# Retuned lead and lag distances for input padding and resident-weight splitting in the first-chunk prologue

A Trainium2 kernel in raw Bass, reviewed for correctness before it was run.

## The reference

~~~python
import numpy as np
import jax
import jax.numpy as jnp
def _softmax(x, axis=-1):
    return jax.nn.softmax(x, axis=axis)
def _gelu(x):
    return jax.nn.gelu(x, approximate=True)
def _silu(x):
    return jax.nn.silu(x)
def _sigmoid(x):
    return jax.nn.sigmoid(x)
def _layernorm(x, axis=-1, eps=1e-05):
    m = jnp.mean(x, axis=axis, keepdims=True)
    v = jnp.var(x, axis=axis, keepdims=True)
    return (x - m) / jnp.sqrt(v + eps)
def _scatter_add(tgt, idx, src, axis=0):
    return tgt.at[idx].add(src)
def _segment_sum(src, seg, n):
    return jax.ops.segment_sum(src, seg, n)
kernel_name = 'mk_rec_standalone_d1_rec_r8_8636de'
def setup_inputs(seed: int=0):
    np.random.seed(seed)
    _w = jnp.asarray
    def _rec_inputs():
        import jax
        import jax.numpy as jnp
        _rk = jax.random.key(seed)
        r_bottom_output = -0.000185639 + 0.999941 * jax.random.normal(jax.random.fold_in(_rk, 1), (2048, 27, 128), jnp.float32)
        return r_bottom_output
    r_bottom_output = _rec_inputs()
    def _L0_rec_setup():
        import jax, jax.numpy as jnp
        import numpy as np
        BATCH, NUM_INPUTS, EMB = (4096, 27, 128)
        TOP_SIZES = [1024, 1024, 512, 256, 1]
        INPUT_DIMS = NUM_INPUTS * (NUM_INPUTS - 1) // 2 + EMB + 1
        _TRIL_R, _TRIL_C = np.tril_indices(NUM_INPUTS, k=-1)
        key = jax.random.key(seed)
        ks = jax.random.split(key, 12)
        inp = {'bottom_output': jax.random.normal(ks[0], (BATCH, NUM_INPUTS, EMB), jnp.float32)}
        dims = [INPUT_DIMS] + TOP_SIZES
        for i in range(5):
            fan_in, fan_out = (dims[i], dims[i + 1])
            W = jax.random.normal(ks[1 + 2 * i], (fan_out, fan_in), jnp.float32) * np.sqrt(2.0 / (fan_in + fan_out))
            b = jax.random.normal(ks[2 + 2 * i], (fan_out,), jnp.float32) * np.sqrt(1.0 / fan_out)
            if i == 0:
                W = W.at[:, -1].set(0.0)
            inp[f'W{i}'] = W
            inp[f'b{i}'] = b
        return inp
    _L0_rec_all = _L0_rec_setup()
    _L0_rec_in = {k: v for k, v in _L0_rec_all.items() if k in ('W0', 'b0', 'W1', 'b1', 'W2', 'b2', 'W3', 'b3', 'W4', 'b4')}
    del _L0_rec_all
    return {'r_bottom_output': r_bottom_output, 'L0_rec_W0': _L0_rec_in['W0'], 'L0_rec_b0': _L0_rec_in['b0'], 'L0_rec_W1': _L0_rec_in['W1'], 'L0_rec_b1': _L0_rec_in['b1'], 'L0_rec_W2': _L0_rec_in['W2'], 'L0_rec_b2': _L0_rec_in['b2'], 'L0_rec_W3': _L0_rec_in['W3'], 'L0_rec_b3': _L0_rec_in['b3'], 'L0_rec_W4': _L0_rec_in['W4'], 'L0_rec_b4': _L0_rec_in['b4']}
def reference(r_bottom_output, L0_rec_W0, L0_rec_b0, L0_rec_W1, L0_rec_b1, L0_rec_W2, L0_rec_b2, L0_rec_W3, L0_rec_b3, L0_rec_W4, L0_rec_b4):
    import jax
    import jax.numpy as jnp
    def _L0_rec_ref(bottom_output, W0, b0, W1, b1, W2, b2, W3, b3, W4, b4):
        import jax, jax.numpy as jnp
        import numpy as np
        BATCH, NUM_INPUTS, EMB = (4096, 27, 128)
        TOP_SIZES = [1024, 1024, 512, 256, 1]
        INPUT_DIMS = NUM_INPUTS * (NUM_INPUTS - 1) // 2 + EMB + 1
        _TRIL_R, _TRIL_C = np.tril_indices(NUM_INPUTS, k=-1)
        b = bottom_output.shape[0]
        bottom_mlp_output = bottom_output[:, 0, :]
        interaction = jnp.einsum('bnd,bmd->bnm', bottom_output, bottom_output)
        interaction_flat = interaction[:, _TRIL_R, _TRIL_C]
        zero_pad = jnp.zeros((b, 1), bottom_output.dtype)
        x = jnp.concatenate([bottom_mlp_output, interaction_flat, zero_pad], axis=1)
        x = jax.nn.relu(x @ W0.T + b0)
        x = jax.nn.relu(x @ W1.T + b1)
        x = jax.nn.relu(x @ W2.T + b2)
        x = jax.nn.relu(x @ W3.T + b3)
        return x @ W4.T + b4
    y = _L0_rec_ref(r_bottom_output, L0_rec_W0, L0_rec_b0, L0_rec_W1, L0_rec_b1, L0_rec_W2, L0_rec_b2, L0_rec_W3, L0_rec_b3, L0_rec_W4, L0_rec_b4)
    return y
_drawn_inputs = setup_inputs
def setup_inputs(seed=0):
    import zlib
    import numpy as np
    out = dict(_drawn_inputs(seed))
    spreads = {}
    factors = {'L0_rec_b0': 8.0, 'L0_rec_b1': 8.0, 'L0_rec_b2': 4.431}
    for name, (base, spread) in spreads.items():
        noise = np.random.default_rng([zlib.crc32(name.encode()), seed]).standard_normal(out[name].shape)
        drawn = base * np.exp(spread * noise) if base else spread * noise
        out[name] = jnp.asarray(drawn.astype(out[name].dtype))
    for name, factor in factors.items():
        out[name] = (out[name] * factor).astype(out[name].dtype)
    return out
~~~

## The kernel before

This version passed the check below.

~~~python
import numpy as np
import concourse.bass as bass
from concourse import mybir
from contextlib import ExitStack
BATCH, INPUTS, EMB = 2048, 27, 128
SIZES = [1024, 1024, 512, 256]
P = 128
CHUNK = 512
CHUNKS = BATCH // CHUNK
SUB = 128
SUBS = CHUNK // SUB
GROUP = 4
QUAD = P // GROUP
SLICE_GROUPS = 8
HALF_GROUPS = SLICE_GROUPS // 2
SCOLS = SLICE_GROUPS * GROUP * INPUTS
BANK = 512
SLICES_SUB = SUB // (GROUP * SLICE_GROUPS)
SLICES = SUBS * SLICES_SUB
HALVES = 2 * SLICES
APART = (INPUTS - 1) // 2
PAIR_TILES = 3
M_TILE = INPUTS // PAIR_TILES
PAIRS_TILE = M_TILE * APART
KT0 = 1 + PAIR_TILES
ZERO_ROW = PAIRS_TILE
XSLOTS = 4
KT1, KT2, KT3 = SIZES[0] // P, SIZES[1] // P, SIZES[2] // P
MT0, MT1, MT2, MT3 = (s // P for s in SIZES)
TILES = MT0 + MT1 + MT2 + MT3
LOAD = 1024
W0_LOADS = KT0
W2_LOADS = KT2 * SIZES[2] // LOAD
REST = W2_LOADS + 1
assert SIZES[0] == KT1 * P == KT3 * SIZES[3] == LOAD and MT1 % 2 == 0 and SLICES % XSLOTS == 0
def pair_features():
    rows = np.full((KT0, P), -1)
    rows[0] = np.arange(EMB)
    for t in range(PAIR_TILES):
        for i in range(PAIRS_TILE):
            m, k = M_TILE * t + i // APART, 1 + i % APART
            flat = (INPUTS + 1) * m + k
            if m == INPUTS - 1:
                r, c = k - 1, k + APART
            else:
                r, c = flat // INPUTS, flat % INPUTS
            hi, lo = max(r, c), min(r, c)
            rows[1 + t, i] = EMB + hi * (hi - 1) // 2 + lo
    rows[KT0 - 1, ZERO_ROW] = EMB + INPUTS * (INPUTS - 1) // 2
    return rows
def rec_program(nc, x_t, x0_t, w0, w1, w2, w3, w4, biases, b4, out):
    f32, f32r = mybir.dt.float32, mybir.dt.float32r
    ALU = mybir.AluOpType
    ACT = mybir.ActivationFunctionType
    ctx = ExitStack()
    with ctx:
        def sb(name, shape, dt=f32):
            return ctx.enter_context(nc.sbuf_tensor(name, shape, dt))
        def sem(name):
            return ctx.enter_context(nc.semaphore(name))
        with nc.sbuf_tensor("w0raw", [P, KT0, SIZES[0]], f32) as w0raw, \
                nc.sbuf_tensor("w2raw", [P, KT2 * SIZES[2]], f32) as w2raw, \
                nc.sbuf_tensor("w3raw", [P, KT3 * SIZES[3]], f32) as w3raw:
            pass
        w0l, w2l = sb("w0l", [P, KT0, SIZES[0]], f32r), sb("w2l", [P, KT2 * SIZES[2]], f32r)
        w3l = sb("w3l", [P, KT3 * SIZES[3]], f32r)
        w0h, w2h = sb("w0h", [P, KT0, SIZES[0]], f32r), sb("w2h", [P, KT2 * SIZES[2]], f32r)
        w3h = sb("w3h", [P, KT3 * SIZES[3]], f32r)
        w1h, w1l = sb("w1h", [P, 2, KT1 * P], f32r), sb("w1l", [P, 2, KT1 * P], f32r)
        w4raw = sb("w4raw", [P, MT3, 1])
        w4s = sb("w4s", [P, MT3, 2], f32r)
        stage = sb("stage", [P, 2, LOAD])
        bias = sb("bias", [P, MT0 + MT1 + MT2 + MT3])
        bias4 = sb("bias4", [P, 1])
        ident = sb("ident", [P, P])
        xraw = sb("xraw", [P, XSLOTS, SCOLS])
        with nc.sbuf_tensor("xpad", [P, 2 * XSLOTS, SLICE_GROUPS * GROUP, QUAD], f32) as xpad:
            pass
        xs = sb("xs", [P, XSLOTS, 2, SLICE_GROUPS * GROUP, QUAD], f32r)
        x0raw = sb("x0raw", [P, CHUNK])
        grams2 = sb("grams2", [P, 2, SLICE_GROUPS, 2, INPUTS])
        grams = sb("grams", [P, SUB // GROUP, INPUTS])
        turned = sb("turned", [P, INPUTS, QUAD])
        sums = sb("sums", [P, INPUTS * INPUTS + APART])
        pairs = sb("pairs", [P, PAIR_TILES * PAIRS_TILE])
        featH, featL = sb("featH", [P, KT0, CHUNK], f32r), sb("featL", [P, KT0, CHUNK], f32r)
        h1h, h1l = sb("h1h", [P, MT0, CHUNK], f32r), sb("h1l", [P, MT0, CHUNK], f32r)
        h2h, h2l = sb("h2h", [P, 2, CHUNK], f32r), sb("h2l", [P, 2, CHUNK], f32r)
        act_out = sb("act_out", [P, 2, CHUNK])
        ysum = sb("ysum", [P, SUBS])
        y = sb("y", [P, CHUNKS * SUBS])
        H3 = MT0 - MT2
        work = ctx.enter_context(nc.psum_tensor("work", [P, 2, BANK], f32))
        acc = ctx.enter_context(nc.psum_tensor("acc", [P, 4, BANK], f32))
        gps = ctx.enter_context(nc.psum_tensor("gps", [P, 2, BANK], f32))
        small_in = sem("small_in")
        w0_in, w23_in = [sem(f"w0_in{n}") for n in range(W0_LOADS)], [sem(f"w23_in{n}") for n in range(REST)]
        w_in = [sem(f"w_in{i}") for i in range(2)]
        x_in = [sem(f"x_in{i}") for i in range(XSLOTS)]
        x0_in = sem("x0_in")
        ident_zero, ident_done, zero_done = sem("ident_zero"), sem("ident_done"), sem("zero_done")
        xpads_zero, pads_done = sem("xpads_zero"), sem("pads_done")
        w0_hi, w0_done = sem("w0_hi"), sem("w0_done")
        w_hi, w_done = sem("w_hi"), sem("w_done")
        w4_hi, w4_done = sem("w4_hi"), sem("w4_done")
        xpad_done = sem("xpad_done")
        xh_done, xl_done = sem("xh_done"), sem("xl_done")
        gram_done, grams_out, half_sums = sem("gram_done"), sem("grams_out"), sem("half_sums")
        turned_done, sums_done, pairs_done = sem("turned_done"), sem("sums_done"), sem("pairs_done")
        pairs_t, pairs_hi, pairs_lo = sem("pairs_t"), sem("pairs_hi"), sem("pairs_lo")
        dense_hi, dense_done = sem("dense_hi"), sem("dense_done")
        left_done, left_relu, left_hi, left_split = sem("left_done"), sem("left_relu"), sem("left_hi"), sem("left_split")
        tile_done, relu_done, hi_done, split_done = sem("tile_done"), sem("relu_done"), sem("hi_done"), sem("split_done")
        logits_done, ysum_done, y_done, out_done = sem("logits_done"), sem("ysum_done"), sem("y_done"), sem("out_done")
        def ge(eng, s, value):
            if not (isinstance(value, int) and value <= 0):
                eng.wait_ge(s, value)
        def at_first(c):
            return isinstance(c, int) and c == 0
        def by_sample(buf, p):
            return buf[:, p % XSLOTS, :].rearrange("p (b n) -> p b n", n=INPUTS)
        def w23(n):
            if n == W2_LOADS:
                return w3raw[:, :], w3h[:, :], w3l[:, :]
            cols = slice(n * LOAD, (n + 1) * LOAD)
            return w2raw[:, cols], w2h[:, cols], w2l[:, cols]
        def parts(g, p):
            return SLICES * (g - 1) + p + 1
        def staged(c, m):
            return 16 * (MT1 // 2 * c + m // 2 + 1)
        EARLY = 2
        def nth(c, layer, m, more=True):
            if layer == 0 and m < EARLY:
                return m if at_first(c) else TILES * c + (m - EARLY if m == 0 else m)
            first = {0: 0, 1: MT0, 2: MT0 + MT1, 3: MT0 + MT1 + MT2 + (1 if more else 0)}
            return TILES * c + first[layer] + m
        def slot(layer, m, more=True):
            return nth(0, layer, m, more) % 2 if (layer, m) != (0, 1) else 1
        FIRST_HALF = MT0 // 2
        places = [(0, 1), (0, 5)]
        for m in range(1, MT1 - 1):
            places += [(m, k) for k in ([0, 2, 6, KT1] if m % 2 == 0 else [0, 3, 6, KT1])]
        places += [(MT1 - 1, 0), (MT1 - 1, 3)]
        IN_L1 = {place: MT0 - FIRST_HALF + h for h, place in enumerate(places)}
        TURNS = {(2, 4): 0, (4, 4): 1, (6, 4): 2, (MT1 - 1, KT1): 3}
        assert MT0 - FIRST_HALF + len(places) == HALVES and len(TURNS) == SUBS
        def before(place):
            return (MT0 - FIRST_HALF + sum(p < place for p in IN_L1), sum(p < place for p in TURNS))
        LEFT, RIGHT = slice(0, CHUNK // 2), slice(CHUNK // 2, CHUNK)
        W0_AFTER = [1, 3, 5, 7]
        W23_AFTER = [11, 12, 13, 14, 15]
        HI_BEHIND = 2
        PAD_AHEAD = 3
        TRANSPOSE_AT = SLICES_SUB + 2
        LEFT_AT = 2 * SLICES_SUB + 3
        LEFT_AFTER = SLICES - LEFT_AT
        def columns(c):
            return RIGHT if at_first(c) else slice(0, CHUNK)
        def ahead(m):
            return range(2 * m + XSLOTS + 1, min(2 * m + XSLOTS + 3, SLICES))
        def pair_bank(first):
            return acc[:, 2, :] if first else gps[:, 0, :]
        def first_banks(p):
            return acc[:, 0:2, :] if p % 2 else gps[:, :, :]
        def first_grams(s):
            return grams2[:, :, :, :, :].rearrange("p a g t n -> p (a g t) n") if s % 2 else grams[:, :, :]
        block = ctx.enter_context(nc.Block())
        def interleave(on_half, on_turn, on_tile, after_tile):
            for m in range(EARLY, MT0):
                on_tile(0, m)
                if m >= FIRST_HALF:
                    on_half(m - FIRST_HALF)
            for m in range(MT1):
                for k in range(KT1 + 1):
                    if (m, k) in IN_L1:
                        on_half(IN_L1[m, k])
                    if (m, k) in TURNS:
                        on_turn(TURNS[m, k])
                    if k == KT1 - 1:
                        on_tile(1, m)
                after_tile(m)
        @block.sync
        def _(sp):
            def load_x(g, p):
                n = SLICES * g + p
                if isinstance(g, int) and n < SLICES + XSLOTS:
                    ge(sp, xpad_done, n - XSLOTS + 1)
                elif p < XSLOTS:
                    sp.wait_ge(gram_done, 2 * (n - XSLOTS + 1))
                else:
                    sp.wait_ge(xl_done, parts(g, p - XSLOTS))
                sp.dma_start(xraw[:, p % XSLOTS, :], x_t[n, :, :]).then_inc(x_in[p % XSLOTS], 16)
            def load_x0(g):
                ge(sp, dense_done, g)
                sp.dma_start(x0raw[:, :], x0_t[g, :, :]).then_inc(x0_in, 16)
            def load_w1(c, m):
                if not (at_first(c) and m < 2):
                    sp.wait_ge(w_done, REST + MT1 * c + m - 1)
                sp.dma_start(stage[:, m % 2, :], w1[m, :, :]).then_inc(w_in[m % 2], 16)
            load_x(0, 0)
            sp.dma_start(w4raw[:, :, :], w4).then_inc(small_in, 16)
            sp.dma_start(bias[:, :], biases).then_inc(small_in, 16)
            sp.dma_start(bias4[:, :], b4.to_broadcast([P, 1])).then_inc(small_in, 16)
            for p in range(1, SLICES):
                load_x(0, p)
                if p in W0_AFTER:
                    n = W0_AFTER.index(p)
                    sp.dma_start(w0raw[:, n, :], w0[n, :, :]).then_inc(w0_in[n], 16)
                if p == W0_AFTER[-1] + 1:
                    load_x0(0)
                if p in W23_AFTER:
                    n = W23_AFTER.index(p)
                    sp.dma_start(w23(n)[0], w2[n, :, :] if n < W2_LOADS else w3).then_inc(w23_in[n], 16)
            def body(c, more):
                if more:
                    load_x0(c + 1)
                    for p in range(XSLOTS):
                        load_x(c + 1, p)
                load_w1(c, 0)
                load_w1(c, 1)
                if more:
                    load_x(c + 1, XSLOTS)
                for m in range(MT1):
                    for p in ahead(m) if more else []:
                        load_x(c + 1, p)
                    if m + 2 < MT1:
                        load_w1(c, m + 2)
            body(0, True)
            with sp.Fori(1, CHUNKS - 1) as c:
                body(c, True)
            body(CHUNKS - 1, False)
            sp.wait_ge(y_done, CHUNKS)
            sp.dma_start(out, y[:, :]).then_inc(out_done, 16)
            sp.wait_ge(out_done, 16)
        @block.gpsimd
        def _(pool):
            pool.memset(ident[:, :], 0.0).then_inc(ident_zero, 1)
            pool.wait_ge(ident_zero, 1)
            pool.affine_select(out=ident[:, :], in_=ident[:, :], compare_op=ALU.not_equal, fill=1.0, base=0,
                               pattern=[[-1, P]], channel_multiplier=1).then_inc(ident_done, 1)
            def input_lo(g, p):
                n = SLICES * g + p
                pool.wait_ge(xh_done, parts(g, p))
                ge(pool, gram_done, 2 * (n - XSLOTS + 1))
                pool.tensor_tensor(xs[:, p % XSLOTS, 1, :, 0:INPUTS], by_sample(xraw, p),
                                   xs[:, p % XSLOTS, 0, :, 0:INPUTS].bitcast(f32), ALU.subtract).then_inc(xl_done, 1)
            def w1_lo(c, m):
                pool.wait_ge(w_hi, REST + MT1 * c + m + 1)
                pool.tensor_tensor(w1l[:, m % 2, :], stage[:, m % 2, :], w1h[:, m % 2, :].bitcast(f32),
                                   ALU.subtract).then_inc(w_done, 1)
            for n in range(W0_LOADS):
                pool.wait_ge(w0_hi, n + 1)
                pool.tensor_tensor(w0l[:, n, :], w0raw[:, n, :], w0h[:, n, :].bitcast(f32), ALU.subtract)\
                    .then_inc(w0_done, 1)
            def w23_lo(n):
                raw, hi, lo = w23(n)
                pool.wait_ge(w_hi, n + 1)
                pool.tensor_tensor(lo, raw, hi.bitcast(f32), ALU.subtract).then_inc(w_done, 1)
            for n in range(REST - 1):
                w23_lo(n)
            pool.wait_ge(gram_done, 2 * SLICES)
            for i in range(XSLOTS):
                pool.memset(xs[:, i, :, :, INPUTS:].bitcast(f32), 0.0).then_inc(pads_done, 1)
            input_lo(1, 0)
            input_lo(1, 1)
            w23_lo(REST - 1)
            input_lo(1, 2)
            def body(c, more):
                if more and not at_first(c):
                    for p in range(XSLOTS - 1):
                        input_lo(c + 1, p)
                w1_lo(c, 0)
                w1_lo(c, 1)
                if more:
                    input_lo(c + 1, XSLOTS - 1)
                    input_lo(c + 1, XSLOTS)
                for m in range(MT1):
                    for p in ahead(m) if more else []:
                        input_lo(c + 1, p)
                    if m + 2 < MT1:
                        w1_lo(c, m + 2)
            body(0, True)
            with pool.Fori(1, CHUNKS - 1) as c:
                body(c, True)
            body(CHUNKS - 1, False)
        @block.scalar
        def _(act):
            def grams_from_psum(g, h):
                n = HALVES * g + h
                act.wait_ge(gram_done, n + 1)
                if h % 2 == 0 and h >= 4:
                    act.wait_ge(half_sums, SLICES * (g - 1) + h // 2 - 1)
                at = h % 2 * HALF_GROUPS
                for q in range(GROUP):
                    rows = slice(q * QUAD, (q + 1) * QUAD)
                    src = gps[rows].rearrange("p b (g t c) -> p (b g) t c", t=2, c=P)
                    last = act.activation(grams2[rows, h // 2 % 2, at:at + HALF_GROUPS, :, :],
                                          src[:, :, :, q * QUAD:q * QUAD + INPUTS], ACT.Copy)
                last.then_inc(grams_out, 1)
            def first_from_psum(p):
                act.wait_ge(gram_done, 2 * (p + 1))
                s = p // SLICES_SUB
                if p % SLICES_SUB == 0:
                    ge(act, turned_done, s - 1)
                at = p % SLICES_SUB * SLICE_GROUPS
                for q in range(GROUP):
                    rows = slice(q * QUAD, (q + 1) * QUAD)
                    src = first_banks(p)[rows, :, 0:HALF_GROUPS * GROUP * INPUTS]
                    src = src.rearrange("p b (g c) -> p b g c", c=GROUP * INPUTS)
                    dst = first_grams(s)[rows, at:at + SLICE_GROUPS, :].rearrange("p (b g) n -> p b g n", b=2)
                    last = act.activation(dst, src[:, :, :, q * INPUTS:(q + 1) * INPUTS], ACT.Copy)
                last.then_inc(grams_out, 2)
            def pairs_hi_part(g, s, first=False):
                act.wait_ge(pairs_t, SUBS * g + s + 1)
                dst = featH[0:PAIRS_TILE, 1:KT0, s * SUB:(s + 1) * SUB]
                src = pair_bank(first)[0:PAIRS_TILE, 0:PAIR_TILES * SUB].rearrange("p (t b) -> p t b", b=SUB)
                act.activation(dst, src, ACT.Copy).then_inc(pairs_hi, 1)
            def relu(c, layer, m, bank, more=True):
                n, row = nth(c, layer, m, more), [0, MT0, MT0 + MT1, MT0 + MT1 + MT2][layer] + m
                act.wait_ge(tile_done, n + 1)
                ge(act, split_done, n - 1)
                cols = columns(c) if layer == 0 else slice(0, CHUNK)
                act.activation(act_out[:, slot(layer, m, more), cols], bank[:, cols], ACT.Relu,
                               bias=bias[:, row:row + 1]).then_inc(relu_done, 1)
            def relu_left(m):
                act.wait_ge(left_done, m + 1)
                ge(act, left_split, m - 1)
                act.activation(act_out[:, m % 2, LEFT], work[:, m % 2, LEFT], ACT.Relu, bias=bias[:, m:m + 1])\
                   .then_inc(left_relu, 1)
            def w0_hi_part(n):
                act.wait_ge(w0_in[n], 16)
                act.activation(w0h[:, n, :], w0raw[:, n, :], ACT.Copy).then_inc(w0_hi, 1)
            def w23_hi(n):
                act.wait_ge(w23_in[n], 16)
                raw, hi, _ = w23(n)
                act.activation(hi, raw, ACT.Copy).then_inc(w_hi, 1)
            def w1_hi(c, m):
                act.wait_ge(w_in[m % 2], staged(c, m))
                act.wait_ge(tile_done, nth(c, 1, m - 2) + 1 if m >= 2 else nth(c, 0, EARLY) + 1)
                act.activation(w1h[:, m % 2, :], stage[:, m % 2, :], ACT.Copy).then_inc(w_hi, 1)
            act.wait_ge(small_in, 48)
            act.activation(w4s[:, :, 0:1], w4raw[:, :, :], ACT.Copy).then_inc(w4_hi, 1)
            act.wait_ge(zero_done, 2)
            for p in range(SLICES):
                first_from_psum(p)
                if p >= TRANSPOSE_AT and (p - TRANSPOSE_AT) % SLICES_SUB == 0:
                    pairs_hi_part(0, (p - TRANSPOSE_AT) // SLICES_SUB, True)
                if p - HI_BEHIND in W0_AFTER:
                    w0_hi_part(W0_AFTER.index(p - HI_BEHIND))
                if p >= LEFT_AT:
                    relu_left(p - LEFT_AT)
                if p - HI_BEHIND in W23_AFTER:
                    w23_hi(W23_AFTER.index(p - HI_BEHIND))
            w23_hi(REST - 2)
            for m in range(LEFT_AFTER, MT0 - 1):
                relu_left(m)
            pairs_hi_part(0, SUBS - 1, True)
            relu_left(MT0 - 1)
            w23_hi(REST - 1)
            def body(c, more):
                def on_half(h):
                    if more:
                        grams_from_psum(c + 1, h)
                def on_turn(s):
                    if more:
                        pairs_hi_part(c + 1, s)
                def on_tile(layer, m):
                    relu(c, layer, m, work[:, m % 2, :])
                    if layer == 0 and m < EARLY + 2:
                        w1_hi(c, m - EARLY)
                def after_tile(m):
                    if m + 2 < MT1:
                        w1_hi(c, m + 2)
                interleave(on_half, on_turn, on_tile, after_tile)
                for m in range(MT2):
                    relu(c, 2, m, acc[:, m, :])
                if more:
                    relu(c + 1, 0, 0, work[:, 0, :])
                for m in range(MT3):
                    relu(c, 3, m, acc[:, m, :], more)
                if more:
                    relu(c + 1, 0, 1, work[:, 1, :])
            for m in range(EARLY):
                relu(0, 0, m, work[:, m, :])
            body(0, True)
            with act.Fori(1, CHUNKS - 1) as c:
                body(c, True)
            body(CHUNKS - 1, False)
        @block.vector
        def _(dve):
            for i in range(XSLOTS):
                dve.memset(xpad[:, 2 * i:2 * i + 2, :, INPUTS:], 0.0).then_inc(xpads_zero, 1)
            def input_hi(g, p):
                n = SLICES * g + p
                dve.wait_ge(x_in[p % XSLOTS], 16 * (SLICES // XSLOTS * g + p // XSLOTS + 1))
                ge(dve, gram_done, 2 * (n - XSLOTS + 1))
                dve.tensor_copy(xs[:, p % XSLOTS, 0, :, 0:INPUTS], by_sample(xraw, p)).then_inc(xh_done, 1)
            def dense_parts(g):
                dve.wait_ge(x0_in, 16 * (g + 1))
                dve.tensor_copy(featH[:, 0, :], x0raw[:, :]).then_inc(dense_hi, 1)
                dve.wait_ge(dense_hi, g + 1)
                dve.tensor_tensor(featL[:, 0, :], x0raw[:, :], featH[:, 0, :].bitcast(f32), ALU.subtract)\
                   .then_inc(dense_done, 1)
            def half_sum(g, p):
                n = SLICES * g + p
                dve.wait_ge(grams_out, 2 * (n + 1))
                ge(dve, turned_done, SUBS * g + p // SLICES_SUB)
                at = p % SLICES_SUB * SLICE_GROUPS
                dve.scalar_tensor_tensor(out=grams[:, at:at + SLICE_GROUPS, :], in0=grams2[:, p % 2, :, 0, :],
                                         scalar=0.5, in1=grams2[:, p % 2, :, 1, :], op0=ALU.mult, op1=ALU.add)\
                   .then_inc(half_sums, 1)
            def choose_pairs(n):
                dve.wait_ge(sums_done, 2 * (n + 1))
                ge(dve, pairs_t, n)
                v = sums[:, 1:1 + APART]
                once = bass.AP(v.tensor, v.offset, [v.ap[0], (INPUTS + 1, INPUTS), (1, APART)])
                dve.tensor_copy(pairs[:, :].rearrange("p (m k) -> p m k", k=APART), once).then_inc(pairs_done, 1)
            def first_pairs(s):
                dve.wait_ge(grams_out, 2 * SLICES_SUB * (s + 1))
                ge(dve, sums_done, 2 * s)
                dve.transpose(turned[:, :, :], first_grams(s).rearrange("p g m -> p m g")).then_inc(turned_done, 1)
                dve.wait_ge(turned_done, s + 1)
                ge(dve, pairs_done, s)
                dve.tensor_copy(sums[:, 0:INPUTS * INPUTS].rearrange("p (i j) -> p i j", j=INPUTS),
                                turned[:, :, 0:INPUTS]).then_inc(sums_done, 1)
                v = turned[:, 0, 0:APART]
                above = bass.AP(v.tensor, v.offset + APART + 1, [v.ap[0], (QUAD + 1, APART)])
                dve.tensor_copy(sums[:, INPUTS * INPUTS:], above).then_inc(sums_done, 1)
                choose_pairs(s)
            def pair_products(g, s):
                n = SUBS * g + s
                dve.wait_ge(half_sums, SLICES_SUB * (n + 1 - SUBS))
                dve.wait_ge(sums_done, 2 * n)
                dve.transpose(turned[:, :, :], grams[:, :, :].rearrange("p g m -> p m g")).then_inc(turned_done, 1)
                dve.wait_ge(turned_done, n + 1)
                dve.wait_ge(pairs_done, n)
                full = turned[:, :, 0:INPUTS]
                dve.tensor_tensor(sums[:, 0:INPUTS * INPUTS].rearrange("p (i j) -> p i j", j=INPUTS),
                                  full, full.rearrange("p i j -> p j i"), ALU.add).then_inc(sums_done, 1)
                v = turned[:, 0, 0:APART]
                above = bass.AP(v.tensor, v.offset + APART + 1, [v.ap[0], (QUAD + 1, APART)])
                below = bass.AP(v.tensor, v.offset + QUAD * (APART + 1), [v.ap[0], (QUAD + 1, APART)])
                dve.tensor_tensor(sums[:, INPUTS * INPUTS:], above, below, ALU.add).then_inc(sums_done, 1)
                choose_pairs(n)
            def half_point(g, h):
                p = h // 2
                if h % 2 == 0:
                    if p + XSLOTS - 1 < SLICES:
                        input_hi(g, p + XSLOTS - 1)
                else:
                    half_sum(g, p)
                    if p % SLICES_SUB == SLICES_SUB - 1:
                        pair_products(g, p // SLICES_SUB)
            def pairs_lo_part(g, s, first=False):
                dve.wait_ge(pairs_hi, SUBS * g + s + 1)
                at = slice(s * SUB, (s + 1) * SUB)
                src = pair_bank(first)[0:PAIRS_TILE, 0:PAIR_TILES * SUB].rearrange("p (t b) -> p t b", b=SUB)
                dve.tensor_tensor(featL[0:PAIRS_TILE, 1:KT0, at], src, featH[0:PAIRS_TILE, 1:KT0, at].bitcast(f32),
                                  ALU.subtract).then_inc(pairs_lo, 1)
            def split(c, layer, m, hi, lo, more=True):
                n, cols = nth(c, layer, m, more), columns(c) if layer == 0 else slice(0, CHUNK)
                full, hi, lo = act_out[:, slot(layer, m, more), cols], hi[:, cols], lo[:, cols]
                dve.wait_ge(relu_done, n + 1)
                dve.tensor_copy(hi, full).then_inc(hi_done, 1)
                dve.wait_ge(hi_done, n + 1)
                dve.tensor_tensor(lo, full, hi.bitcast(f32), ALU.subtract).then_inc(split_done, 1)
            def split_left(m):
                full, hi, lo = act_out[:, m % 2, LEFT], h1h[:, m, LEFT], h1l[:, m, LEFT]
                dve.wait_ge(left_relu, m + 1)
                dve.tensor_copy(hi, full).then_inc(left_hi, 1)
                dve.wait_ge(left_hi, m + 1)
                dve.tensor_tensor(lo, full, hi.bitcast(f32), ALU.subtract).then_inc(left_split, 1)
            def pad_input(p):
                dve.wait_ge(x_in[p % XSLOTS], 16 * (p // XSLOTS + 1))
                ge(dve, gram_done, 2 * (p - 2 * XSLOTS + 1))
                dve.tensor_copy(xpad[:, p % (2 * XSLOTS), :, 0:INPUTS], by_sample(xraw, p)).then_inc(xpad_done, 1)
            dve.memset(featH[:, KT0 - 1, :].bitcast(f32), 0.0).then_inc(zero_done, 1)
            dve.memset(featL[:, KT0 - 1, :].bitcast(f32), 0.0).then_inc(zero_done, 1)
            dve.wait_ge(zero_done, 2)
            dve.wait_ge(xpads_zero, XSLOTS)
            for p in range(PAD_AHEAD):
                pad_input(p)
            dve.wait_ge(w4_hi, 1)
            dve.tensor_tensor(w4s[:, :, 1:2], w4raw[:, :, :], w4s[:, :, 0:1].bitcast(f32), ALU.subtract)\
               .then_inc(w4_done, 1)
            for p in range(SLICES):
                if p > TRANSPOSE_AT and (p - TRANSPOSE_AT) % SLICES_SUB == 1:
                    pairs_lo_part(0, (p - TRANSPOSE_AT) // SLICES_SUB, True)
                if p > LEFT_AT:
                    split_left(p - LEFT_AT - 1)
                if p + PAD_AHEAD < SLICES:
                    pad_input(p + PAD_AHEAD)
                if p >= SLICES_SUB and p % SLICES_SUB == 0:
                    first_pairs(p // SLICES_SUB - 1)
                if p == LEFT_AT - 2:
                    dense_parts(0)
            first_pairs(SUBS - 1)
            for m in range(LEFT_AFTER - 1, MT0 - 2):
                split_left(m)
            pairs_lo_part(0, SUBS - 1, True)
            for m in range(MT0 - 2, MT0):
                split_left(m)
            for p in range(XSLOTS - 1):
                input_hi(1, p)
            def body(c, more):
                def on_half(h):
                    if more:
                        half_point(c + 1, h)
                def on_turn(s):
                    if more:
                        pairs_lo_part(c + 1, s)
                def on_tile(layer, m):
                    if layer == 0:
                        split(c, 0, m, h1h[:, m, :], h1l[:, m, :])
                        if more and m < EARLY + XSLOTS - 1 and not at_first(c):
                            input_hi(c + 1, m - EARLY)
                    else:
                        split(c, 1, m, h2h[:, m % 2, :], h2l[:, m % 2, :])
                def after_tile(m):
                    if more and m == 0:
                        dense_parts(c + 1)
                interleave(on_half, on_turn, on_tile, after_tile)
                for m in range(MT2):
                    split(c, 2, m, h1h[:, H3 + m, :], h1l[:, H3 + m, :])
                if more:
                    split(c + 1, 0, 0, h1h[:, 0, :], h1l[:, 0, :])
                for m in range(MT3):
                    split(c, 3, m, h2h[:, m, :], h2l[:, m, :], more)
                if more:
                    split(c + 1, 0, 1, h1h[:, 1, :], h1l[:, 1, :])
                dve.wait_ge(logits_done, c + 1)
                dve.tensor_reduce(ysum[:, :], acc[:, 3, 0:2 * SUBS].rearrange("p (s t) -> p s t", t=2),
                                  mybir.AxisListType.X, ALU.add).then_inc(ysum_done, 1)
                dve.wait_ge(ysum_done, c + 1)
                at = slice(c * SUBS, (c + 1) * SUBS) if isinstance(c, int) else bass.ts(c, SUBS)
                dve.tensor_scalar(y[:, at], ysum[:, :], bias4[:, 0:1], None, ALU.add).then_inc(y_done, 1)
            for m in range(EARLY):
                split(0, 0, m, h1h[:, m, :], h1l[:, m, :])
            body(0, True)
            with dve.Fori(1, CHUNKS - 1) as c:
                body(c, True)
            body(CHUNKS - 1, False)
        @block.tensor
        def _(pe):
            def product(dst, wh, wl, ah, al, start, stop):
                pe.matmul(dst, wl, ah, start=start, stop=False)
                pe.matmul(dst, wh, ah, start=False, stop=False)
                return pe.matmul(dst, wh, al, start=False, stop=stop)
            def first_gram(p):
                pe.wait_ge(xpad_done, p + 1)
                ge(pe, grams_out, 2 * (p - 1))
                for k in range(SLICE_GROUPS):
                    four = xpad[:, p % (2 * XSLOTS), k * GROUP:(k + 1) * GROUP, :]
                    at = k % HALF_GROUPS * GROUP * INPUTS
                    last = pe.matmul(first_banks(p)[:, k // HALF_GROUPS, at:at + GROUP * INPUTS],
                                     four.rearrange("p b n -> p (b n)"), four[:, :, 0:INPUTS], start=True, stop=True)
                last.then_inc(gram_done, 2)
            def gram_half(g, h, turned_before):
                n, p = HALVES * g + h, h // 2
                pe.wait_ge(xh_done, parts(g, p))
                pe.wait_ge(xl_done, parts(g, p))
                pe.wait_ge(grams_out, n)
                pe.wait_ge(pairs_lo, SUBS * g + turned_before)
                for j in range(HALF_GROUPS):
                    k = h % 2 * HALF_GROUPS + j
                    four = slice(k * GROUP, (k + 1) * GROUP)
                    last = pe.matmul(gps[:, j // 2, j % 2 * 2 * P:(j % 2 + 1) * 2 * P],
                                     xs[:, p % XSLOTS, 0, four, :].rearrange("p b n -> p (b n)"),
                                     xs[:, p % XSLOTS, :, four, :].rearrange("p t b n -> p t (b n)"),
                                     start=True, stop=True)
                last.then_inc(gram_done, 1)
            def transpose_pairs(g, s, halves_before, first=False):
                pe.wait_ge(pairs_done, SUBS * g + s + 1)
                if first:
                    ge(pe, pairs_lo, s)
                else:
                    pe.wait_ge(grams_out, HALVES * g + halves_before)
                for t in range(PAIR_TILES):
                    last = pe.transpose(pair_bank(first)[0:PAIRS_TILE, t * SUB:(t + 1) * SUB],
                                        pairs[:, t * PAIRS_TILE:(t + 1) * PAIRS_TILE], ident[:, :])
                last.then_inc(pairs_t, 1)
            def layer0_products(m, samples):
                cols = slice(m * P, (m + 1) * P)
                for k in range(KT0):
                    rows = slice(0, P if k == 0 else PAIRS_TILE if k < KT0 - 1 else ZERO_ROW + 1)
                    last = product(work[:, m % 2, samples], w0h[rows, k, cols], w0l[rows, k, cols],
                                   featH[rows, k, samples], featL[rows, k, samples], k == 0, k == KT0 - 1)
                return last
            def layer0_left(m):
                if m == 0:
                    pe.wait_ge(w0_done, W0_LOADS)
                    pe.wait_ge(dense_done, 1)
                    pe.wait_ge(pairs_lo, SUBS // 2)
                ge(pe, left_relu, m - 1)
                layer0_products(m, LEFT).then_inc(left_done, 1)
            def layer0(c, m):
                if m == 0:
                    pe.wait_ge(dense_done, c + 1)
                    pe.wait_ge(pairs_lo, SUBS * (c + 1))
                if at_first(c) and m < EARLY:
                    pe.wait_ge(left_relu, MT0 - 1 + m)
                if m >= EARLY:
                    pe.wait_ge(relu_done, nth(c, 0, m) - 1)
                layer0_products(m, columns(c)).then_inc(tile_done, 1)
            def layer1(c, m, k):
                if k == 0:
                    pe.wait_ge(w_done, REST + MT1 * c + m + 1)
                    pe.wait_ge(relu_done, nth(c, 1, m) - 1)
                if m == 0 and at_first(c):
                    pe.wait_ge(left_split, k + 1)
                if m == 0:
                    pe.wait_ge(split_done, nth(c, 0, max(k, EARLY)) + (k >= EARLY))
                cols = slice(k * P, (k + 1) * P)
                last = product(work[:, m % 2, :], w1h[:, m % 2, cols], w1l[:, m % 2, cols],
                               h1h[:, k, :], h1l[:, k, :], k == 0, k == KT1 - 1)
                if k == KT1 - 1:
                    last.then_inc(tile_done, 1)
            def layer2(c, k, ms):
                pe.wait_ge(split_done, nth(c, 1, k) + 1)
                for m in ms:
                    cols = slice(k * SIZES[2] + m * P, k * SIZES[2] + (m + 1) * P)
                    last = product(acc[:, m, :], w2h[:, cols], w2l[:, cols], h2h[:, k % 2, :], h2l[:, k % 2, :],
                                   k == 0, k == KT2 - 1)
                    if k == KT2 - 1:
                        last.then_inc(tile_done, 1)
            def layer3(c, m):
                for k in range(KT3):
                    if m == 0:
                        pe.wait_ge(split_done, nth(c, 2, k) + 1)
                    cols = slice(k * SIZES[3] + m * P, k * SIZES[3] + (m + 1) * P)
                    last = product(acc[:, m, :], w3h[:, cols], w3l[:, cols], h1h[:, H3 + k, :], h1l[:, H3 + k, :],
                                   k == 0, k == KT3 - 1)
                last.then_inc(tile_done, 1)
            def layer4(c, more):
                pe.wait_ge(w4_done, 1)
                pe.wait_ge(split_done, nth(c, 3, MT3 - 1, more) + 1)
                for s in range(SUBS):
                    for k in range(MT3):
                        at = slice(s * SUB, (s + 1) * SUB)
                        dst = acc[:, 3, 2 * s:2 * s + 2]
                        pe.matmul(dst, h2h[:, k, at], w4s[:, k, :], start=k == 0, stop=False)
                        last = pe.matmul(dst, h2l[:, k, at], w4s[:, k, :], start=False, stop=k == MT3 - 1)
                last.then_inc(logits_done, 1)
            pe.wait_ge(ident_done, 1)
            for p in range(SLICES):
                first_gram(p)
                if p >= TRANSPOSE_AT and (p - TRANSPOSE_AT) % SLICES_SUB == 0:
                    transpose_pairs(0, (p - TRANSPOSE_AT) // SLICES_SUB, 0, True)
                if p >= LEFT_AT:
                    layer0_left(p - LEFT_AT)
            for m in range(LEFT_AFTER, MT0 - 1):
                layer0_left(m)
            transpose_pairs(0, SUBS - 1, 0, True)
            layer0_left(MT0 - 1)
            for m in range(EARLY):
                layer0(0, m)
            def body(c, more):
                for m in range(EARLY, MT0):
                    layer0(c, m)
                    if m == FIRST_HALF:
                        pe.wait_ge(pads_done, XSLOTS)
                    if more and m >= FIRST_HALF:
                        gram_half(c + 1, m - FIRST_HALF, 0)
                for m in range(MT1):
                    for k in range(KT1):
                        layer1(c, m, k)
                        if more and (m, k) in IN_L1:
                            gram_half(c + 1, IN_L1[m, k], before((m, k))[1])
                        if more and (m, k) in TURNS:
                            transpose_pairs(c + 1, TURNS[m, k], before((m, k))[0])
                    if m:
                        if m == 1:
                            pe.wait_ge(w_done, W2_LOADS)
                        layer2(c, m - 1, range(MT2 // 2))
                        if more and (m, KT1) in IN_L1:
                            gram_half(c + 1, IN_L1[m, KT1], before((m, KT1))[1])
                        if more and (m, KT1) in TURNS:
                            transpose_pairs(c + 1, TURNS[m, KT1], before((m, KT1))[0])
                        layer2(c, m - 1, range(MT2 // 2, MT2))
                layer2(c, KT2 - 1, range(MT2))
                if more:
                    layer0(c + 1, 0)
                pe.wait_ge(w_done, REST)
                for m in range(MT3):
                    layer3(c, m)
                if more:
                    layer0(c + 1, 1)
                layer4(c, more)
            body(0, True)
            with pe.Fori(1, CHUNKS - 1) as c:
                body(c, True)
            body(CHUNKS - 1, False)
def kernel(**inputs):
    import concourse.bacc as _bacc
    from concourse.bass_utils import run_bass_kernel_spmd as _run
    x = np.ascontiguousarray(inputs["r_bottom_output"])
    W = [np.ascontiguousarray(inputs[f"L0_rec_W{i}"]) for i in range(5)]
    b = [np.ascontiguousarray(inputs[f"L0_rec_b{i}"]) for i in range(5)]
    xs = x.reshape(GROUP, QUAD, CHUNKS * SUBS, INPUTS, EMB)
    x_t = xs.transpose(2, 1, 0, 3, 4).reshape(CHUNKS * SLICES, SLICE_GROUPS * GROUP * INPUTS, EMB).transpose(0, 2, 1)
    x0_t = x[:, 0, :].reshape(P, CHUNKS, SUBS, EMB).transpose(1, 3, 2, 0).reshape(CHUNKS, EMB, CHUNK)
    rows = pair_features()
    w0 = np.zeros((KT0, P, SIZES[0]), W[0].dtype)
    w0[rows >= 0] = W[0].T[rows[rows >= 0]]
    w1 = W[1].reshape(MT1, P, KT1, P).transpose(0, 3, 2, 1).reshape(MT1, P, KT1 * P)
    w2 = W[2].T.reshape(KT2, P, SIZES[2]).transpose(1, 0, 2).reshape(P, W2_LOADS, LOAD).transpose(1, 0, 2)
    w3 = W[3].T.reshape(KT3, P, SIZES[3]).transpose(1, 0, 2).reshape(P, KT3 * SIZES[3])
    w4 = W[4].reshape(MT3, P, 1).transpose(1, 0, 2)
    biases = np.concatenate([v.reshape(-1, P) for v in b[:4]]).T
    nc = _bacc.Bacc("TRN2", target_bir_lowering=False, num_devices=1, dynamic_dma_scratch_size=1024)
    arrays = {}
    def given(name, a):
        arrays[name] = np.ascontiguousarray(a)
        return nc.dram_tensor(name, arrays[name].shape, mybir.dt.from_np(a.dtype), kind="ExternalInput").ap()
    args = [given("x_t", x_t), given("x0_t", x0_t), given("w0_t", w0), given("w1_t", w1), given("w2_t", w2),
            given("w3_t", w3), given("w4_t", w4), given("biases", biases), given("b4", b[4].reshape(1, 1))]
    out = nc.dram_tensor("out_0", (BATCH, 1), mybir.dt.float32, kind="ExternalOutput").ap()
    rec_program(nc, *args, out.rearrange("(p t) a -> p (t a)", p=P))
    r = _run(nc, [arrays], core_ids=[0])
    return r.results[0]["out_0"]
~~~

## The change

The change tightens the software pipeline that runs before the steady-state body. ScalarE rounds each resident block of W0 and W2 to its high part one slice after the block's DMA is issued, not two, so GpSimd can start the low parts sooner. VectorE pads input slices two ahead of the Gram matmuls, not three, which shortens the padding work at the start. The arithmetic and buffer layout are meant to stay as they were.

~~~diff
--- before.py
+++ after.py
@@ -148,10 +148,10 @@
             return (MT0 - FIRST_HALF + sum(p < place for p in IN_L1), sum(p < place for p in TURNS))
         LEFT, RIGHT = slice(0, CHUNK // 2), slice(CHUNK // 2, CHUNK)
         W0_AFTER = [1, 3, 5, 7]
         W23_AFTER = [11, 12, 13, 14, 15]
-        HI_BEHIND = 2
-        PAD_AHEAD = 3
+        HI_BEHIND = 1
+        PAD_AHEAD = 2
         TRANSPOSE_AT = SLICES_SUB + 2
         LEFT_AT = 2 * SLICES_SUB + 3
         LEFT_AFTER = SLICES - LEFT_AT
         def columns(c):
~~~

## The check

The check is the build for the chip, then a run in the instruction-level simulator with its race detector on. The run must end, and the outputs must be finite and agree with the reference within bounds. The ways it can end:

A. it passes
B. a data race: two accesses to the same memory (SBUF, PSUM or DRAM) that nothing orders, a PSUM bank conflict among them
C. a semaphore race: a wait that different increments can meet, or an increment or clear that is not ordered with a wait and can change what the wait sees
D. deadlock or hang: instructions wait on each other for ever, whether the build finds the cycle, the simulator stops, or the run times out
E. NaN or inf turns up in an output or on the way
F. wrong values: finite, but they differ from the reference by more than the check allows
G. a read of memory that was never written or still holds another tile's data, or an access out of bounds
H. the build refuses the kernel: no space, an operand or instruction that the hardware rules do not allow, or a check of the builder such as low-precision accumulation
I. the chip stops the program with an error

## The review, before the run

**Constants.** `SLICES_SUB` = 4, `SLICES` = 16, `TRANSPOSE_AT` = 6, `LEFT_AT` = 11, `W2_LOADS` = 4, `REST` = 5. Only the prologue reads `HI_BEHIND` and `PAD_AHEAD`.

**PAD_AHEAD = 2 (safe).**
- Slices 0 and 1 are padded before the loop, and trip p pads slice p+2 while p+2 < 16. All 16 slices are padded once, so `xpad_done` still ends at 16.
- `first_pairs(0)` at p=4 waits `grams_out` ≥ 8, which needs slices 0..3. Those were padded by trip 1.
- `pairs_lo_part(0)` at p=7 needs PE's transpose after `first_gram(6)`. Slice 6 was padded at trip 4.
- `split_left(0)` at p=12 needs `layer0_left(0)` after `first_gram(11)`. Slice 11 was padded at trip 9, `dense_parts(0)` runs at trip 9, and the second `pairs_lo` comes at trip 11.
- `load_x` waits `xpad_done` ≥ n-3 and slot reuse waits `gram_done`. Neither depends on the lead, so there is no cycle.

**HI_BEHIND = 1 on W0 (safe).** `w0_hi_part(0..3)` now runs at p = 2, 4, 6, 8, once each. Each waits its own `w0_in[n]`. The in-place `w0l`/`w0raw` subtract waits `w0_hi` ≥ n+1.

**HI_BEHIND = 1 on W2/W3 (least trusted).** The condition is `if p - HI_BEHIND in W23_AFTER`, with `W23_AFTER = [11, 12, 13, 14, 15]`.
- With a lag of 2, trips 13, 14, 15 issue blocks 0, 1, 2. Two hand-written calls after the loop, `w23_hi(REST - 2)` and `w23_hi(REST - 1)`, issue blocks 3 and 4. That is five increments of `w_hi`.
- With a lag of 1, trips 12, 13, 14, 15 issue blocks 0, 1, 2, 3. The call `w23_hi(REST - 2)` still follows and issues block 3 again. That is six increments.

The second call waits only `w23_in[3]` ≥ 16, which is already met, so ScalarE goes straight into another `act.activation(hi, raw, ACT.Copy)`. GpSimd's `w23_lo(3)` waits `w_hi` ≥ 4, which the first copy satisfies. It then runs `pool.tensor_tensor(lo, raw, hi.bitcast(f32), ALU.subtract)`.

Two conflicts have nothing to order them:
- ScalarE rewrites `w2h[:, 3072:4096]` while GpSimd reads it.
- ScalarE reads `w2raw[:, 3072:4096]` while GpSimd writes `w2l` there. These are the same bytes, because `w2raw` is freed and `w2l` is allocated in its place.

They also overlap in time. By the rates on the Trainium skill's ScalarE and GPSIMD pages, 1024 elements cost about 1 µs on ScalarE and over 2 µs on GpSimd, and both start when the first copy ends. GpSimd has only blocks 0..2 before this, released earlier. If ScalarE read the residual, `w2h` would hold the wrong high part.

**Later counts.** `w_hi` stays one too high.
- `w23_lo(4)` waits ≥ 5, which the duplicate meets, so the `w3h` read loses its direct wait. `input_lo(1, 1)` precedes it, so in time the W3 copy is probably finished.
- `w1_lo(c, m)` waits `REST + MT1*c + m + 1`, now met one copy early. GpSimd may therefore read `w1h` while ScalarE writes it.

These are further unordered pairs, but they come after the block 3 conflict.

**Other outcomes.**
- Semaphores: `w_hi` is raised only by ScalarE, so no wait has competing incrementers.
- Hang: an extra increment releases waits early and blocks nothing.
- Build: instruction shapes and dtypes are unchanged, and no assert ties the tail calls to `HI_BEHIND`.
- PSUM: bank handoffs through `gram_done`, `grams_out`, `pairs_hi` and `pairs_lo` are untouched.
- Values: wrong W2 high parts or an early W3 or W1 split could corrupt the output, but the race detector sees the conflict during the prologue.

Chances: A 2%, B 91%, C 2%, D 1%, E 1%, F 2%, G 1%, H 0%, I 0%.

Forecast: B

## The result

The version failed with a data race.

~~~text
RaceCondition: Single-core race (core 0)
WRITE(w2h) without proper synchronization with prior op WRITE(w2h) which is Activation instruction #81, but this WRITE is only synchronized with Activation instructions through #67.
Prior Instruction I-797 : ACT Activation wait:S[w23_in3]>=16 out=[dt.float32r@w2h_set+3072:[[4096, 128], [1, 1024]]] in=[dt.float32@w2raw_set+3072:[[4096, 128], [1, 1024]], 0, 1, 0] func=ActivationFunctionType.Copy  update:S[w_hi]++1
Current Instruction I-799 : ACT Activation wait:S[w23_in3]>=16 out=[dt.float32r@w2h_set+3072:[[4096, 128], [1, 1024]]] in=[dt.float32@w2raw_set+3072:[[4096, 128], [1, 1024]], 0, 1, 0] func=ActivationFunctionType.Copy  update:S[w_hi]++1
~~~

## The repair

A later version passed the same check. Against the failing version:

~~~diff
--- before.py
+++ after.py
@@ -149,10 +149,10 @@
         LEFT, RIGHT = slice(0, CHUNK // 2), slice(CHUNK // 2, CHUNK)
         W0_AFTER = [1, 3, 5, 7]
         W23_AFTER = [11, 12, 13, 14, 15]
-        HI_BEHIND = 1
+        HI_BEHIND = 2
         PAD_AHEAD = 2
         TRANSPOSE_AT = SLICES_SUB + 2
-        LEFT_AT = 2 * SLICES_SUB + 3
+        LEFT_AT = 2 * SLICES_SUB + 4
         LEFT_AFTER = SLICES - LEFT_AT
         def columns(c):
             return RIGHT if at_first(c) else slice(0, CHUNK)
~~~

## Why

**The fault.** `HI_BEHIND` is used inside the prologue loop, but the two calls that finish the job after the loop are written out by hand for a lag of 2.

- In the loop, `if p - HI_BEHIND in W23_AFTER` issues block `W23_AFTER.index(p - HI_BEHIND)`, with `W23_AFTER = [11, 12, 13, 14, 15]` and p up to 15.
- After the loop come `w23_hi(REST - 2)` and `w23_hi(REST - 1)`, which are blocks 3 and 4 since `REST` is 5.
- With a lag of 2, trips 13, 14 and 15 issue blocks 0, 1 and 2. The tail completes the five.
- With a lag of 1, trips 12 to 15 issue blocks 0 to 3. The tail then issues block 3 a second time.

Both block-3 copies write `w2h` columns 3072 to 4095. Both wait only for `w23_in[3]` to reach 16. This is the pair in the message, with the same output `w2h_set+3072` and the same wait `S[w23_in3]>=16`.

**The two numbers in the message.** The ScalarE activations can be counted from 1. There is one for `w4s`, four per `first_from_psum`, and the single ones in the order of the loop body.

- `first_from_psum(13)` ends at 66, and `relu_left(2)` in trip 13 is 67.
- In trip 15, `first_from_psum(15)` is 76 to 79, `relu_left(4)` is 80 and `w23_hi(3)` is 81. The tail's repeat is 82.
- `relu_left(4)` waits `left_done` ≥ 5. TensorE's `layer0_left(4)` had waited `left_relu` ≥ 3, which is the completion of `relu_left(2)`, number 67.

So at 82 ScalarE has proof of its own completions only through 67, and no wait that ScalarE has passed covers 81. The detector does not take program order on ScalarE as proof that the earlier write has finished.

**The repair.** `HI_BEHIND = 2` removes the fault. Blocks 0 to 2 are issued in the loop and blocks 3 and 4 in the tail, so each part of `w2h` and `w3h` is written once and `w_hi` gets five prologue increments again. This is a cure: the extra instruction is gone, and so is the excess count on which later waits would have run early.

`LEFT_AT = 2 * SLICES_SUB + 4` has nothing to do with the repeated copy. It moves the left-half tiles and `dense_parts(0)` one trip later, and `LEFT_AFTER` follows it from 5 to 4. No call of `w23_hi` depends on it. `PAD_AHEAD = 2` stays in the passing version, so it was not at fault.

**What is not settled.**
- `HI_BEHIND = 2` alone, with the old `LEFT_AT`, was not run.
- Keeping the lag of 1 and deleting `w23_hi(REST - 2)` would also leave one copy per block by the count above. It was not run.
- The report names one pair, so it does not show whether the ScalarE and GpSimd accesses to block 3 would have been reported too. The shorter lag for W0 drew no report before this one, which does not prove it safe.

## On a chip

The two block-3 writes alone may do little, because the Trainium skill's PSUM page calls the ScalarE queue strict FIFO and the two copies are equal while `w2raw` is unchanged. By the code the duplicate could still do harm: GpSimd may put the residual into `w2l`, which the allocation order places over `w2raw`, while the second copy reads it, and the sixth prologue `w_hi` increment lets `w1_lo(0, 0)`, which waits for 6, run before any `w1_hi`. No chip run is shown.

## The review in hindsight

The forecast was right, and the deciding step was listing the blocks per trip for both lags: "The call `w23_hi(REST - 2)` still follows and issues block 3 again." That is the pair in the message.

One flaw is real. Under "Two conflicts have nothing to order them" the review named only ScalarE against GpSimd. The tool reported ScalarE against ScalarE, the two writes of `w2h` themselves. The review saw that the second call's only wait was already met, but did not ask whether any wait proved the first copy finished.

The effect of the extra `w_hi` was also understated. The words "met one copy early" were correct, but `w1_lo(0, 0)` waits for `REST + 0 + 0 + 1` = 6, and four loop copies, the duplicate and the W3 copy already make 6. That wait therefore no longer covers either the W1 load into `stage` or `w1_hi(0, 0)`.

## What to carry to other kernels

When a pipeline lag is a named constant, look for prologue or tail calls written out by hand for its old value, and list which item each trip and each tail call handles under the new one. Every item must come out exactly once. A repeated item can be a second unordered write even on the same engine, since between two ScalarE activations this detector asks for a wait or an explicit drain that proves the first one finished. It also adds an increment to any counting semaphore that the item raises, so every later threshold on it needs recounting.
